# A change to a kernel

A Trainium2 kernel in raw Bass. Each change is traced through the code before it is run; then its result is given, and at the end why.

## The inputs

From the reference program:

~~~python
kernel_name = 'mk_conv_seq_d2_conv_nhwc512_r4_1cea1b'
~~~

The reference program's inputs, by name, type and shape:

~~~text
x: float32 [4, 16, 16, 128]
L0_conv_wf: float32 [128, 16]
L0_conv_bf: float32 [16]
L0_conv_wg: float32 [128, 16]
L0_conv_bg: float32 [16]
L0_conv_wh: float32 [128, 64]
L0_conv_bh: float32 [64]
L0_conv_wo: float32 [64, 128]
L0_conv_bo: float32 [128]
L0_conv_gamma: float32 [1]
L0_conv_wc: float32 [256, 128]
L0_conv_bc: float32 [128]
L0_conv_bn_scale: float32 [128]
L0_conv_bn_bias: float32 [128]
L0_conv_bn_mean: float32 [128]
L0_conv_bn_var: float32 [128]
L1_conv_w_q: float32 [128, 128]
L1_conv_b_q: float32 [128]
L1_conv_w_k: float32 [128, 128]
L1_conv_b_k: float32 [128]
L1_conv_w_v: float32 [128, 128]
L1_conv_b_v: float32 [128]
L1_conv_w_o: float32 [128, 128]
L1_conv_b_o: float32 [128]
~~~

## The kernel

This version passes the check below. Lines that stand in the diff are not repeated here, as marked.

~~~python
from contextlib import ExitStack
import numpy as np
import concourse.bass as bass
from concourse import mybir
ALU = mybir.AluOpType
ACT = mybir.ActivationFunctionType
F32 = mybir.dt.float32
AX = mybir.AxisListType
P = 128
B, H, W, C = 4, 16, 16, 128
N = H * W
T = N // P
D0 = C // 8
DH = C // 2
HEADS, D = 8, 16
HALF, J = 2, 4
G = C // D
I, E = 4, 2
PIX = N // HEADS
PH, PW = H // 2, W // 2
POOLED = PH * PW
PP = POOLED // HEADS
M = G * PP
# ... lines 24 to 30 stand in the diff
        "bn_bias": 1, "bn_mean": 1, "ident": P}
KV = 2 * E * D + D
LATE = {"wkv": G * KV, "wq": C, "wo1": C, "bq": I, "bk": M, "bv": D, "inv_count": POOLED, "bo1": 1}
def columns(fields):
    at, out = 0, {}
    for name, width in fields.items():
        out[name] = slice(at, at + width)
        at += width
    return out, at
def build(nc, first_d, x_d, prep_d, late_d, out_t):
    with ExitStack() as ctx:
        def sb(name, *shape):
            return ctx.enter_context(nc.sbuf_tensor(name, [P, *shape], F32))
        def bank(name):
            return ctx.enter_context(nc.psum_tensor(name, [P, 512], F32))
        def sem(name):
            return ctx.enter_context(nc.semaphore(name))
        at_f, n_f = columns(FIRST)
        at_p, n_p = columns(PREP)
        at_l, n_l = columns(LATE)
        first, prep, late = sb("first", n_f), sb("prep", n_p), sb("late", n_l)
        def f_(name, rows=slice(0, P)):
            return first[rows, at_f[name]]
        def p_(name, rows=slice(0, P)):
            return prep[rows, at_p[name]]
        def l_(name, rows=slice(0, P)):
            return late[rows, at_l[name]]
        ident = p_("ident")
        x_rest = sb("x_rest", B - 1, N)
        f = sb("f", B, N)
        g = sb("g", B, N)
# ... lines 62 to 74 stand in the diff
        q_raw = sb("q_raw", B, N)
        q_heads = sb("q_heads", B, HALF, I, PIX)
        k_rows = sb("k_rows", B, HALF, J, M)
        k_heads = sb("k_heads", B, HALF, E, J, M)
        v_t = sb("v_t", B, HEADS, M)
        v_heads = sb("v_heads", B, HEADS // 2, 2, VW)
        max1 = sb("max1", B, HALF, E * J)
        d1 = sb("d1", B, HALF, E * J, M)
        p1 = sb("p1", B, HALF, E * J * M)
        pt1 = sb("pt1", B, HALF, 4, P)
        rsum1 = sb("rsum1", B, HALF * E * J)
# ... lines 86 to 97 stand in the diff
        warm_clear, fg_clear, y_clear, k_clear, v_clear, v_ones = (
# ... lines 99 to 108 stand in the diff
            sem("kv_ps"), sem("k_biased"), sem("k_dve"), sem("k_act"), sem("vt_kept"), sem("v_ps_done"),
            sem("v_kept"))
        s1_ps, sub1_done, exp1_done, pt1_ps, pt1_kept, o_ps_done = (
            sem("s1_ps"), sem("sub1_done"), sem("exp1_done"), sem("pt1_ps"), sem("pt1_kept"), sem("o_ps_done"))
        o_kept, o_turned, res_ps, res_kept, stored = (sem("o_kept"), sem("o_turned"), sem("res_ps"),
                                                      sem("res_kept"), sem("stored"))
# ... lines 115 to 121 stand in the diff
        @block.sync
        def _(sp):
            sp.dma_start(first[:], first_d).then_inc(first_in, 16)
            sp.dma_start(prep[:], prep_d).then_inc(prep_in, 16)
            sp.dma_start(x_rest[:].rearrange("c b n -> c (b n)"), x_d).then_inc(x_in, 16)
            sp.dma_start(late[:], late_d).then_inc(late_in, 16)
            for b in range(B):
                sp.wait_ge(res_kept, b + 1)
                sp.dma_start(out_t[:, b * N:(b + 1) * N], res[:, b, :]).then_inc(stored, 16)
            sp.wait_ge(stored, 16 * B)
        @block.gpsimd
# ... lines 133 to 149 stand in the diff
            def project_fg(b):
# ... lines 151 to 158 stand in the diff
            def weights_2():
                pe.wait_ge(wow_kept, 1)
                mm(bk_y[:, w3_at], p_("wh_t", slice(0, DH)), wow[0:DH, :], start=True, stop=True)
                mm(bk_y[:, c_at], p_("wc1"), p_("bo"), start=True, stop=False)
                mm(bk_y[:, c_at], wow[0:DH, :], p_("bh", slice(0, DH)), start=False, stop=True).then_inc(w3_ps, 1)
# ... lines 164 to 207 stand in the diff
                    last = mm(bk_q[:, s * P:(s + 1) * P], pixels, l_("wq"), start=True, stop=True)
# ... lines 209 to 225 stand in the diff
            def scores_1(b, s):
                pe.wait_ge(q_kept, b + 1)
                pe.wait_ge(k_dve, b + 1)
                pe.wait_ge(k_act, b + 1)
                if b >= 1:
                    pe.wait_ge(pt1_kept, HALF * (b - 1) + s + 1)
                mm(bk_s1[s][:, :], q_heads[:, b, s].rearrange("c i p -> c (i p)"),
                   k_heads[:, b, s].rearrange("c e j m -> c (e j m)"), start=True, stop=True).then_inc(s1_ps, 1)
            def turn_1(b, s):
                pe.wait_ge(exp1_done, HALF * b + s + 1)
                for k in range(4):
                    last = turn(bk_s1[s][:, k * P:(k + 1) * P], p1[:, b, s, k * P:(k + 1) * P], ident)
# ... lines 238 to 244 stand in the diff
                    last = mm(o_ps[:, at:at + 2 * VW], pt1[:, b, s, k, :],
                              v_heads[:, b, s * 2 + k % 2].rearrange("m h v -> m (h v)"), start=True, stop=True)
# ... lines 247 to 255 stand in the diff
                    mm(bk_k[:, 0:P], warm[:], warm[:], start=True, stop=True)
# ... lines 257 to 322 stand in the diff
                    act.wait_ge(bn_ready, 1)
                sc.activation(y[:, b, 0:H, :].rearrange("c h w -> c (h w)"), bk_y[:, 0:N], ACT.Relu,
                              bias=bn_bias[:], scale=bn_scale[:]).then_inc(y_kept, 1)
            def keep_vt(b):
                act.wait_ge(kv_ps, b + 1)
                sc.copy(v_t[V0:V0 + D, b].rearrange("c h m -> c (h m)"), bk_k[V0:V0 + D, :]).then_inc(vt_kept, 1)
            def spread_keys(b):
                act.wait_ge(k_biased, b + 1)
                if b == 0:
                    act.wait_ge(k_clear, 1)
                for e, j in BLOCKS[:ACT_BLOCKS]:
                    last = sc.copy(*spread_block(b, e, j))
                last.then_inc(k_act, 1)
            def exp_1(b, s):
                act.wait_ge(sub1_done, HALF * b + s + 1)
                sc.activation(p1[:, b, s, :], d1[:, b, s].rearrange("n h m -> n (h m)"), ACT.Exp,
                              scale=1.0 / TEMP).then_inc(exp1_done, 1)
# ... lines 340 to 377 stand in the diff
            steps = [0]
            def step(ins):
# ... lines 380 to 395 stand in the diff
                    dve.wait_ge(y_clear, 1)
                v.tensor_reduce(xp_sum[:, b, :, 0:PW - 1], windows(y, b, 0, PW - 1, 3), AX.XY, ALU.add)
                step(v.tensor_reduce(xp_sum[:, b, :, PW - 1:PW], windows(y, b, PW - 1, 1, 2), AX.XY, ALU.add))
                v.tensor_tensor(xp[:, b, :], xp_sum[:, b].rearrange("c h w -> c (h w)"), l_("inv_count"),
                                ALU.mult).then_inc(pooled, 1)
            def turn_q(b):
                dve.wait_ge(q_ps, b + 1)
                v.transpose(q_raw[:, b, :], bk_q[:, 0:N]).then_inc(q_turned, 1)
            def bias_keys(b):
                dve.wait_ge(kv_ps, b + 1)
                step_k = v.tensor_tensor(
                    k_rows[0:V0, b].rearrange("c s j m -> c (s j) m"), bk_k[0:V0, :].rearrange("c (h m) -> c h m", m=M),
                    l_("bk", slice(0, V0)).unsqueeze(1).to_broadcast([V0, HEADS, M]), ALU.add)
                step_k.then_inc(k_biased, 1)
            def spread_keys(b):
                dve.wait_ge(k_biased, b + 1)
                if b == 0:
                    dve.wait_ge(k_clear, 1)
                for e, j in BLOCKS[ACT_BLOCKS:]:
                    last = v.tensor_copy(*spread_block(b, e, j))
                last.then_inc(k_dve, 1)
            def keep_v(b):
                dve.wait_ge(v_ps_done, b + 1)
                if b == 0:
# ... lines 420 to 426 stand in the diff
                dve.wait_ge(s1_ps, HALF * b + s + 1)
                sc1 = bk_s1[s][:].rearrange("n (h m) -> n h m", m=M)
# ... lines 429 to 490 stand in the diff
    return bass.AP(start.tensor, start.offset, [start.ap[0], (2 * W, PH), (2, n), (W, 3), (1, wide)])
_IN = ["first", "x_rest", "prep", "late"]
def packed(fields, given):
    at, n = columns(fields)
    out = np.zeros((P, n), np.float32)
    for name, a in given.items():
        out[:a.shape[0], at[name]] = a
    return out
def kernel(**inputs):
    import concourse.bacc as bacc
    from concourse.bass_utils import run_bass_kernel_spmd
    a = {k: np.asarray(v) for k, v in inputs.items()}
    l0 = {k[8:]: v for k, v in a.items() if k.startswith("L0_conv_")}
    l1 = {k[8:]: v for k, v in a.items() if k.startswith("L1_conv_")}
    def none(*shape):
        return np.zeros(shape, np.float32)
    def col(v):
        return v.reshape(-1, 1)
    sides = [np.array([3] * (n - 1) + [2]) for n in (PH, PW)]
    x_t = a["x"].reshape(B * N, C).T
    wk, wv = (l1[n].reshape(C, G, D) for n in ("w_k", "w_v"))
    bk = np.repeat(l1["b_k"].reshape(G, D).T, PP, 1)
    given = {
        "first": packed(FIRST, {
            "wfg": np.concatenate([l0["wf"], none(C, 32 - D0), l0["wg"]], 1), "bf": col(l0["bf"]),
            "bg": np.concatenate([none(32, 1), col(l0["bg"])]), "var": col(l0["bn_var"]), "x0": x_t[:, :N]}),
        "prep": packed(PREP, {
            "wo_t": l0["wo"].T, "wc1": l0["wc"][:C], "wc2": l0["wc"][C:], "wh_t": l0["wh"].T,
            "gamma": np.broadcast_to(l0["gamma"].reshape(1, 1), (P, 1)), "bc": col(l0["bc"]), "bo": col(l0["bo"]),
            "bh": col(l0["bh"]), "bn_scale": col(l0["bn_scale"]), "bn_bias": col(l0["bn_bias"]),
            "bn_mean": col(l0["bn_mean"]), "ident": np.eye(P, dtype=np.float32)}),
        "late": packed(LATE, {
            "wkv": np.concatenate([wk, none(C, G, D), none(C, G, D), wk, wv], 2).reshape(C, G * KV),
            "wq": l1["w_q"], "wo1": l1["w_o"], "bq": np.tile(l1["b_q"].reshape(I, E * D).T, (J, 1)),
            "bk": np.concatenate([bk, none(D, M), none(D, M), bk]),
            "bv": np.tile(np.repeat(l1["b_v"].reshape(G, D), PP, 0), (2, 1)),
            "inv_count": np.broadcast_to((1.0 / np.outer(*sides)).reshape(1, POOLED), (P, POOLED)),
            "bo1": col(l1["b_o"])}),
    }
    arrays = {**given, "x_rest": np.ascontiguousarray(x_t[:, N:])}
    nc = bacc.Bacc("TRN2", target_bir_lowering=False, num_devices=1)
    args = [nc.dram_tensor(f"in_{k}", arrays[k].shape, F32, kind="ExternalInput").ap() for k in _IN]
    out = nc.dram_tensor("out_t", (C, B * N), F32, kind="ExternalOutput").ap()
    build(nc, *args, out)
    r = run_bass_kernel_spmd(nc, [{f"in_{k}": arrays[k] for k in _IN}], core_ids=[0])
    return np.ascontiguousarray(r.results[0]["out_t"].T).reshape(B, H, W, C)
~~~

## The check

Each version is built for the chip and then run in the instruction-level simulator with its race detector on. The run must end, and the outputs must be finite and agree with the reference within bounds. A version can fail by a data race, a semaphore race, a deadlock, NaN or inf, wrong values, a read of memory that it has not written, or a refusal by the build. The simulator fills memory that was never written with NaN and refuses most reads of bytes that still belong to an earlier tile. The race detector takes semaphore waits and drains, with what follows from them, as order. Queue order serves between TensorE's matmuls and transposes, except in the row-tile case below; on another engine it does not order a compute instruction's write after an earlier compute instruction's read, whatever the distance. It also counts as data races, when nothing orders them, two engines on one PSUM bank and 32-partition quadrant, reads included; two matmuls from different row tiles of one tiling mode into one bank and quadrant; and two Pool instructions in which different Q7 cores both read or both write the same 16 partitions, the cores being counted from each operand's start partition. A wait on an engine's compute instruction covers its earlier compute instructions. Most reads of SBUF or PSUM bytes last written under another tensor's name are refused, padding included.

## Change 1, to the kernel above

~~~diff
--- before.py
+++ after.py
@@ -24,7 +24,7 @@
 Q = 32
 VW = D + 1
 EPS = 1e-3
-WARM = 8
+WARM = 5
 TEMP = float(np.sqrt(D))
 FIRST = {"wfg": 48, "bf": 1, "bg": 1, "var": 1, "x0": N}
 PREP = {"wo_t": DH, "wc1": C, "wc2": C, "wh_t": C, "gamma": 1, "bc": 1, "bo": 1, "bh": 1, "bn_scale": 1,
@@ -62,13 +62,13 @@
         wow = sb("wow", C)
         w3 = sb("w3", C)
         wsum = sb("wsum", C)
-        var_eps, std, rstd, bn_scale, bn_const, bn_mid, bn_bias = (
-            sb(n, 1) for n in ("var_eps", "std", "rstd", "bn_scale", "bn_const", "bn_mid", "bn_bias"))
+        var_eps, neg_half, rstd, bn_scale, bn_const, bn_mid, bn_bias = (
+            sb(n, 1) for n in ("var_eps", "neg_half", "rstd", "bn_scale", "bn_const", "bn_mid", "bn_bias"))
         val0 = sb("val0", B, T, C)
         nmax0, sum0, rsum0 = sb("nmax0", B, T), sb("sum0", B, T), sb("rsum0", B, T)
         p0 = sb("p0", B, T, N)
         p0n = sb("p0n", B, T, N)
-        pt0 = sb("pt0", B, T, N)
+        pt0 = sb("pt0", B, T, T, P)
         y = sb("y", B, H + 1, W)
         xp_sum = sb("xp_sum", B, PH, PW)
         xp = sb("xp", B, POOLED)
@@ -86,12 +86,13 @@
         o_rows = sb("o_rows", B, HALF, J, E, D)
         o_cols = sb("o_cols", B, N)
         res = sb("res", B, N)
-        warm = sb("warm", P)
-        bk_fg, bk_s0, bk_pt0, bk_y = bank("bk_fg"), bank("bk_s0"), bank("bk_pt0"), bank("bk_y")
-        bk_q, bk_s1a, bk_s1b, bk_k = bank("bk_q"), bank("bk_s1a"), bank("bk_s1b"), bank("bk_k")
-        bk_s1 = [bk_s1a, bk_s1b]
+        warm, warm_exp = sb("warm", P), sb("warm_exp", 1)
+        bk_fg, bk_y, bk_q, bk_k = bank("bk_fg"), bank("bk_y"), bank("bk_q"), bank("bk_k")
+        bk_s0 = [bank("bk_s0a"), bank("bk_s0b")]
+        bk_s1 = [bank("bk_s1a"), bank("bk_s1b")]
         wow_at, w3_at, c_at = slice(0, C), slice(C, 2 * C), slice(2 * C, 2 * C + 1)
-        v_ps = bk_y[:, 448:512]
+        v0_ps = bk_y[:, 0:T * C]
+        v1_ps = bk_y[:, 448:512]
         o_ps = bk_q[:, 0:HALF * E * J * VW]
         V0 = 2 * E * D
         first_in, x_in, prep_in, late_in = sem("first_in"), sem("x_in"), sem("prep_in"), sem("late_in")
@@ -99,10 +100,11 @@
             sem("warm_clear"), sem("fg_clear"), sem("y_clear"), sem("k_clear"), sem("v_clear"), sem("v_ones"))
         wsum_made, wow_ps, wow_kept, w3_ps, w3_kept, c_kept = (
             sem("wsum_made"), sem("wow_ps"), sem("wow_kept"), sem("w3_ps"), sem("w3_kept"), sem("c_kept"))
-        var_ready, std_ready, bn_ready, dve_step = (sem("var_ready"), sem("std_ready"), sem("bn_ready"),
-                                                    sem("dve_step"))
-        fg_ps, f_kept, g_kept, v0_ps, v0_kept = sem("fg_ps"), sem("f_kept"), sem("g_kept"), sem("v0_ps"), sem("v0_kept")
-        s0_ps, max0_ready, exp0_done, p0_ready = sem("s0_ps"), sem("max0_ready"), sem("exp0_done"), sem("p0_ready")
+        rstd_inputs, rstd_ready, bn_ready, dve_step = sem("rstd_inputs"), sem("rstd_ready"), sem("bn_ready"), sem("dve_step")
+        fg_ps, f_kept, g_dve, g_act = sem("fg_ps"), sem("f_kept"), sem("g_dve"), sem("g_act")
+        v0_done, v0_kept = sem("v0_done"), sem("v0_kept")
+        s0_ps, max0_ready, exp0_done = sem("s0_ps"), sem("max0_ready"), sem("exp0_done")
+        rsum0_ready, p0_dve, p0_pool = sem("rsum0_ready"), sem("p0_dve"), sem("p0_pool")
         pt0_ps, pt0_kept, y_ps, y_kept = sem("pt0_ps"), sem("pt0_kept"), sem("y_ps"), sem("y_kept")
         pooled, q_ps, q_turned, q_kept = sem("pooled"), sem("q_ps"), sem("q_turned"), sem("q_kept")
         kv_ps, k_biased, k_dve, k_act, vt_kept, v_ps_done, v_kept = (
@@ -115,7 +117,8 @@
         def image(b):
             return f_("x0") if b == 0 else x_rest[:, b - 1, :]
         BLOCKS = [(e, j) for e in range(E) for j in range(J)]
-        ACT_BLOCKS = 5
+        ACT_BLOCKS = 4
+        DVE_IMAGES = 1
         def spread_block(b, e, j):
             return (k_heads[j * Q:(j + 1) * Q, b, :, e, j, :], k_rows[e * Q:(e + 1) * Q, b, :, j, :])
         block = ctx.enter_context(nc.Block())
@@ -133,17 +136,36 @@
         def _(pool):
             nc.gpsimd.memset(f[:], 0.0).then_inc(fg_clear, 1)
             nc.gpsimd.memset(g[:], 0.0).then_inc(fg_clear, 1)
+            nc.gpsimd.memset(neg_half[:], -0.5).then_inc(rstd_inputs, 1)
+            pool.wait_ge(first_in, 16)
+            nc.gpsimd.tensor_scalar(var_eps[:], f_("var"), EPS, None, ALU.add).then_inc(rstd_inputs, 1)
+            pool.wait_ge(rstd_inputs, 2)
+            nc.gpsimd.tensor_tensor(rstd[:], var_eps[:], neg_half[:], ALU.pow).then_inc(rstd_ready, 1)
             pool.wait_ge(prep_in, 16)
             nc.gpsimd.tensor_tensor(wsum[:], p_("wc1"), p_("wc2"), ALU.add).then_inc(wsum_made, 1)
             nc.gpsimd.memset(y[:, :, H, :], 0.0).then_inc(y_clear, 1)
+            nc.gpsimd.memset(k_heads[:], 0.0).then_inc(k_clear, 1)
             nc.gpsimd.memset(v_heads[:], 0.0).then_inc(v_clear, 1)
-            nc.gpsimd.memset(k_heads[:], 0.0).then_inc(k_clear, 1)
-            pool.wait_ge(late_in, 16)
-            bias = l_("bq").unsqueeze(1).unsqueeze(3).to_broadcast([P, HALF, I, PIX])
-            for b in range(B):
+            pool.wait_ge(v_clear, 1)
+            for s in range(2):
+                nc.gpsimd.memset(v_heads[64 * s:64 * s + 64, :, :, s, D:VW], 1.0).then_inc(v_ones, 1)
+            pool.wait_ge(v_ones, 2)
+            def norm_0(b, t):
+                pool.wait_ge(rsum0_ready, T * (b - DVE_IMAGES) + t + 1)
+                nc.gpsimd.tensor_tensor(p0n[:, b, t, :], p0[:, b, t, :], rsum0[:, b, t:t + 1].to_broadcast([P, N]),
+                                        ALU.mult).then_inc(p0_pool, 1)
+            def bias_q(b):
+                if b == 0:
+                    pool.wait_ge(late_in, 16)
                 pool.wait_ge(q_turned, b + 1)
                 nc.gpsimd.tensor_tensor(q_heads[:, b], q_raw[:, b, :].rearrange("c (s i p) -> c s i p", s=HALF, i=I),
-                                        bias, ALU.add).then_inc(q_kept, 1)
+                                        l_("bq").unsqueeze(1).unsqueeze(3).to_broadcast([P, HALF, I, PIX]),
+                                        ALU.add).then_inc(q_kept, 1)
+            for b in range(B):
+                if b + 1 < B:
+                    norm_0(b + 1, 0)
+                    norm_0(b + 1, 1)
+                bias_q(b)
         @block.tensor
         def _(pe):
             mm, turn = nc.tensor.matmul, nc.tensor.transpose
@@ -151,8 +173,14 @@
                 pe.wait_ge(x_in if b else first_in, 16)
                 if b >= 1:
                     pe.wait_ge(f_kept, b)
-                    pe.wait_ge(g_kept, b)
+                    wait_g(b)
+                if b >= 3:
+                    pe.wait_ge(res_kept, b - 2)
                 mm(bk_fg[0:48, 0:N], f_("wfg"), image(b), start=True, stop=True).then_inc(fg_ps, 1)
+            def wait_g(images):
+                pe.wait_ge(g_dve, min(images, DVE_IMAGES))
+                if images > DVE_IMAGES:
+                    pe.wait_ge(g_act, images - DVE_IMAGES)
             def weights_1():
                 pe.wait_ge(prep_in, 16)
                 mm(bk_y[0:DH, wow_at], p_("wo_t"), p_("wc1"), start=True, stop=True).then_inc(wow_ps, 1)
@@ -164,44 +192,48 @@
             def values_0(b):
                 if b == 0:
                     pe.wait_ge(w3_kept, 1)
+                    pe.wait_ge(c_kept, 1)
                 else:
-                    pe.wait_ge(pt0_kept, b)
+                    pe.wait_ge(y_kept, b)
                 for t in range(T):
-                    last = mm(bk_pt0[:, t * C:(t + 1) * C], image(b)[:, t * P:(t + 1) * P], w3[:], start=True, stop=True)
-                last.then_inc(v0_ps, 1)
-            def scores_0(b):
-                if b == 0:
-                    pe.wait_ge(fg_clear, 2)
-                pe.wait_ge(f_kept, b + 1)
-                pe.wait_ge(g_kept, b + 1)
-                if b >= 1:
-                    pe.wait_ge(exp0_done, T * b)
-                for t in range(T):
-                    last = mm(bk_s0[:, t * N:(t + 1) * N], g[:, b, t * P:(t + 1) * P], f[:, b, :], start=True, stop=True)
-                last.then_inc(s0_ps, 1)
-            def turn_0(b):
-                pe.wait_ge(v0_kept, b + 1)
-                for t in range(T):
-                    pe.wait_ge(p0_ready, T * b + t + 1)
-                    for m in range(T):
-                        last = turn(bk_pt0[:, m * N + t * P:m * N + (t + 1) * P], p0n[:, b, t, m * P:(m + 1) * P], ident)
+                    last = mm(v0_ps[:, t * C:(t + 1) * C], image(b)[:, t * P:(t + 1) * P], w3[:], start=True, stop=True)
+                last.then_inc(v0_done, 1)
+            def scores_0(b, t):
+                if t == 0:
+                    if b == 0:
+                        pe.wait_ge(fg_clear, 2)
+                    pe.wait_ge(f_kept, b + 1)
+                    wait_g(b + 1)
+                if b >= 1:
+                    pe.wait_ge(pt0_kept, T * (b - 1) + t + 1)
+                mm(bk_s0[t][:, 0:N], g[:, b, t * P:(t + 1) * P], f[:, b, :], start=True, stop=True).then_inc(s0_ps, 1)
+            def turn_0(b, t):
+                if b == 0:
+                    pe.wait_ge(prep_in, 16)
+                if b < DVE_IMAGES:
+                    pe.wait_ge(p0_dve, T * b + t + 1)
+                else:
+                    pe.wait_ge(p0_pool, T * (b - DVE_IMAGES) + t + 1)
+                for m in range(T):
+                    last = turn(bk_s0[t][:, m * P:(m + 1) * P], p0n[:, b, t, m * P:(m + 1) * P], ident)
                 last.then_inc(pt0_ps, 1)
             def conv_0(b):
                 if b == 0:
                     pe.wait_ge(wsum_made, 1)
-                    pe.wait_ge(c_kept, 1)
                 else:
                     pe.wait_ge(v_kept, 2 * b)
+                pe.wait_ge(v0_kept, b + 1)
                 mm(bk_y[:, 0:N], wsum[:], image(b), start=True, stop=False)
-                pe.wait_ge(pt0_kept, b + 1)
+                pe.wait_ge(pt0_kept, T * (b + 1))
                 for m in range(T):
-                    last = mm(bk_y[:, 0:N], val0[:, b, m, :], pt0[:, b, m, :], start=False, stop=(m == T - 1))
+                    last = mm(bk_y[:, 0:N].rearrange("c (t n) -> c t n", t=T), val0[:, b, m, :], pt0[:, b, :, m, :],
+                              start=False, stop=(m == T - 1))
                 last.then_inc(y_ps, 1)
             def queries(b):
                 if b == 0:
                     pe.wait_ge(late_in, 16)
-                if b >= 2:
-                    pe.wait_ge(o_kept, b - 1)
+                if b >= 1:
+                    pe.wait_ge(o_kept, HALF * b)
                 pe.wait_ge(y_kept, b + 1)
                 for s in range(HALF):
                     pixels = y[:, b, s * H // 2:(s + 1) * H // 2, :].rearrange("c h w -> c (h w)")
@@ -209,17 +241,19 @@
                 last.then_inc(q_ps, 1)
             def keys_values(b):
                 pe.wait_ge(pooled, b + 1)
-                if b >= 2:
-                    pe.wait_ge(res_kept, b - 1)
+                if b >= 1:
+                    pe.wait_ge(k_biased, b)
+                    pe.wait_ge(vt_kept, b)
                 out = bk_k[0:KV, :].rearrange("c (h g p) -> c h g p", h=HEADS, g=G)
                 for gk in range(G):
                     last = mm(out[:, :, gk, :], l_("wkv")[:, gk * KV:(gk + 1) * KV], xp[:, b, :], start=True, stop=True)
                 last.then_inc(kv_ps, 1)
             def turn_values(b):
                 pe.wait_ge(vt_kept, b + 1)
+                pe.wait_ge(v0_kept, min(b + 2, B))
                 pe.wait_ge(y_kept, b + 1)
                 for k in range(HEADS // 2):
-                    last = turn(v_ps[:, k * D:(k + 1) * D],
+                    last = turn(v1_ps[:, k * D:(k + 1) * D],
                                 v_t[V0:V0 + D, b, 2 * k:2 * k + 2, :].rearrange("c h m -> c (h m)"),
                                 ident[V0:V0 + D, V0:V0 + D])
                 last.then_inc(v_ps_done, 1)
@@ -238,7 +272,7 @@
                 last.then_inc(pt1_ps, 1)
             def attend_1(b, s):
                 pe.wait_ge(v_kept, 2 * (b + 1))
-                pe.wait_ge(q_turned, min(b + 2, B))
+                pe.wait_ge(q_turned, b + 1)
                 pe.wait_ge(pt1_kept, HALF * b + s + 1)
                 for k in range(4):
                     at = (s * 4 + k) * 2 * VW
@@ -247,9 +281,11 @@
                 last.then_inc(o_ps_done, 1)
             def conv_1(b):
                 pe.wait_ge(o_turned, b + 1)
-                pe.wait_ge(k_biased, min(b + 2, B))
-                pe.wait_ge(vt_kept, min(b + 2, B))
-                mm(bk_k[:, 0:N], l_("wo1"), o_cols[:, b, :], start=True, stop=True).then_inc(res_ps, 1)
+                pe.wait_ge(f_kept, min(b + 3, B))
+                wait_g(min(b + 3, B))
+                if b >= 1:
+                    pe.wait_ge(res_kept, b)
+                mm(bk_fg[:, 0:N], l_("wo1"), o_cols[:, b, :], start=True, stop=True).then_inc(res_ps, 1)
             def warm_up():
                 pe.wait_ge(warm_clear, 1)
                 for _ in range(WARM):
@@ -257,66 +293,63 @@
             warm_up()
             project_fg(0)
             weights_1()
-            scores_0(0)
+            scores_0(0, 0)
+            scores_0(0, 1)
             weights_2()
+            values_0(0)
+            turn_0(0, 0)
+            turn_0(0, 1)
             project_fg(1)
-            values_0(0)
-            scores_0(1)
-            turn_0(0)
             conv_0(0)
+            scores_0(1, 0)
+            scores_0(1, 1)
             values_0(1)
             for b in range(B):
                 queries(b)
-                if b >= 1:
-                    turn_1(b - 1, 0)
-                    turn_1(b - 1, 1)
-                else:
+                keys_values(b)
+                turn_values(b)
+                if b >= 1:
+                    conv_1(b - 1)
+                if b + 1 < B:
+                    turn_0(b + 1, 0)
+                    turn_0(b + 1, 1)
+                scores_1(b, 0)
+                if b + 2 < B:
                     project_fg(b + 2)
-                if b + 1 < B:
-                    turn_0(b + 1)
-                keys_values(b)
-                if b >= 1:
-                    attend_1(b - 1, 0)
-                    attend_1(b - 1, 1)
-                if b + 2 < B:
-                    scores_0(b + 2)
-                turn_values(b)
-                scores_1(b, 0)
                 scores_1(b, 1)
-                if b >= 1:
-                    conv_1(b - 1)
                 if b + 1 < B:
                     conv_0(b + 1)
-                if b + 2 < B:
+                turn_1(b, 0)
+                if b + 2 < B:
+                    scores_0(b + 2, 0)
+                    scores_0(b + 2, 1)
                     values_0(b + 2)
-                if b + 3 < B:
-                    project_fg(b + 3)
-            turn_1(B - 1, 0)
-            turn_1(B - 1, 1)
-            attend_1(B - 1, 0)
-            attend_1(B - 1, 1)
+                turn_1(b, 1)
+                attend_1(b, 0)
+                attend_1(b, 1)
             conv_1(B - 1)
         @block.scalar
         def _(act):
             sc = nc.scalar
-            def keep_fg(b):
+            def keep_f(b):
                 act.wait_ge(fg_ps, b + 1)
                 if b == 0:
                     act.wait_ge(fg_clear, 2)
                 sc.activation(f[0:D0, b, :], bk_fg[0:D0, 0:N], ACT.Identity, bias=f_("bf", slice(0, D0))).then_inc(f_kept, 1)
+            def keep_g(b):
+                act.wait_ge(fg_ps, b + 1)
                 sc.activation(g[0:D0, b, :], bk_fg[32:32 + D0, 0:N], ACT.Identity,
-                              bias=f_("bg", slice(32, 32 + D0))).then_inc(g_kept, 1)
+                              bias=f_("bg", slice(32, 32 + D0))).then_inc(g_act, 1)
             def keep_v0(b):
-                act.wait_ge(v0_ps, b + 1)
-                sc.copy(val0[:, b].rearrange("m t c -> m (t c)"), bk_pt0[:, 0:N]).then_inc(v0_kept, 1)
-            def exp_0(b):
-                act.wait_ge(max0_ready, b + 1)
-                for t in range(T):
-                    sc.activation(p0[:, b, t, :], bk_s0[:, t * N:(t + 1) * N], ACT.Exp, bias=nmax0[:, b, t:t + 1],
-                                  scale=1.0, accum_out=sum0[:, b, t:t + 1]).then_inc(exp0_done, 1)
-            def keep_pt0(b):
-                act.wait_ge(pt0_ps, b + 1)
-                sc.copy(pt0[:, b].rearrange("m t n -> m (t n)"), bk_pt0[:, :]).then_inc(pt0_kept, 1)
+                act.wait_ge(v0_done, b + 1)
+                sc.copy(val0[:, b].rearrange("m t c -> m (t c)"), v0_ps).then_inc(v0_kept, 1)
+            def exp_0(b, t):
+                act.wait_ge(max0_ready, T * b + t + 1)
+                sc.activation(p0[:, b, t, :], bk_s0[t][:, 0:N], ACT.Exp, bias=nmax0[:, b, t:t + 1],
+                              scale=1.0, accum_out=sum0[:, b, t:t + 1]).then_inc(exp0_done, 1)
+            def keep_pt0(b, t):
+                act.wait_ge(pt0_ps, T * b + t + 1)
+                sc.copy(pt0[:, b, t].rearrange("m k n -> m (k n)"), bk_s0[t][:, 0:N]).then_inc(pt0_kept, 1)
             def norm_relu(b):
                 act.wait_ge(y_ps, b + 1)
                 if b == 0:
@@ -340,38 +373,41 @@
             def keep_pt1(b, s):
                 act.wait_ge(pt1_ps, HALF * b + s + 1)
                 sc.copy(pt1[:, b, s].rearrange("m k n -> m (k n)"), bk_s1[s][:, :]).then_inc(pt1_kept, 1)
-            act.wait_ge(var_ready, 1)
-            sc.activation(std[:], var_eps[:], ACT.Sqrt).then_inc(std_ready, 1)
-            keep_fg(0)
-            exp_0(0)
-            keep_fg(1)
+            act.wait_ge(warm_clear, 1)
+            sc.activation(warm_exp[:], warm[:, 0:1], ACT.Exp)
+            keep_f(0)
+            exp_0(0, 0)
+            exp_0(0, 1)
             keep_v0(0)
-            exp_0(1)
-            keep_pt0(0)
+            keep_pt0(0, 0)
+            keep_pt0(0, 1)
+            keep_f(1)
+            keep_g(1)
             norm_relu(0)
+            exp_0(1, 0)
+            exp_0(1, 1)
             keep_v0(1)
             for b in range(B):
-                if b >= 1:
-                    keep_pt1(b - 1, 0)
-                    keep_pt1(b - 1, 1)
-                else:
-                    keep_fg(b + 2)
-                if b + 1 < B:
-                    keep_pt0(b + 1)
                 keep_vt(b)
                 spread_keys(b)
-                if b + 2 < B:
-                    exp_0(b + 2)
+                if b + 1 < B:
+                    keep_pt0(b + 1, 0)
+                    keep_pt0(b + 1, 1)
+                if b + 2 < B:
+                    keep_f(b + 2)
                 exp_1(b, 0)
+                if b + 2 < B:
+                    keep_g(b + 2)
+                if b + 1 < B:
+                    norm_relu(b + 1)
                 exp_1(b, 1)
-                if b + 1 < B:
-                    norm_relu(b + 1)
-                if b + 2 < B:
+                keep_pt1(b, 0)
+                if b + 2 < B:
+                    exp_0(b + 2, 0)
+                keep_pt1(b, 1)
+                if b + 2 < B:
+                    exp_0(b + 2, 1)
                     keep_v0(b + 2)
-                if b + 3 < B:
-                    keep_fg(b + 3)
-            keep_pt1(B - 1, 0)
-            keep_pt1(B - 1, 1)
         @block.vector
         def _(dve):
             v = nc.vector
@@ -380,16 +416,23 @@
                 steps[0] += 1
                 ins.then_inc(dve_step, 1)
                 dve.wait_ge(dve_step, steps[0])
-            def max_0(b):
-                dve.wait_ge(s0_ps, b + 1)
-                v.tensor_reduce(nmax0[:, b, :], bk_s0[:].rearrange("n (t m) -> n t m", t=T), AX.X, ALU.max,
-                                negate=True).then_inc(max0_ready, 1)
-            def norm_0(b):
-                dve.wait_ge(exp0_done, T * (b + 1))
-                step(v.reciprocal(rsum0[:, b, :], sum0[:, b, :]))
-                for t in range(T):
-                    v.tensor_scalar(p0n[:, b, t, :], p0[:, b, t, :], rsum0[:, b, t:t + 1], None,
-                                    ALU.mult).then_inc(p0_ready, 1)
+            def keep_g(b):
+                dve.wait_ge(fg_ps, b + 1)
+                if b == 0:
+                    dve.wait_ge(fg_clear, 2)
+                v.tensor_scalar(g[0:D0, b, :], bk_fg[32:32 + D0, 0:N], f_("bg", slice(32, 32 + D0)), None,
+                                ALU.add).then_inc(g_dve, 1)
+            def max_0(b, t):
+                dve.wait_ge(s0_ps, T * b + t + 1)
+                v.tensor_reduce(nmax0[:, b, t:t + 1], bk_s0[t][:, 0:N], AX.X, ALU.max, negate=True).then_inc(max0_ready, 1)
+            def norm_0(b, t):
+                dve.wait_ge(exp0_done, T * b + t + 1)
+                step(v.reciprocal(rsum0[:, b, t:t + 1], sum0[:, b, t:t + 1]))
+                v.tensor_scalar(p0n[:, b, t, :], p0[:, b, t, :], rsum0[:, b, t:t + 1], None,
+                                ALU.mult).then_inc(p0_dve, 1)
+            def rsum_0(b, t):
+                dve.wait_ge(exp0_done, T * b + t + 1)
+                v.reciprocal(rsum0[:, b, t:t + 1], sum0[:, b, t:t + 1]).then_inc(rsum0_ready, 1)
             def pool_1(b):
                 dve.wait_ge(y_kept, b + 1)
                 if b == 0:
@@ -420,7 +463,7 @@
                     dve.wait_ge(v_ones, 2)
                 for s in range(2):
                     r = slice(64 * s, 64 * s + 64)
-                    v.tensor_tensor(v_heads[r, b, :, s, 0:D], v_ps[r, :].rearrange("m (k v) -> m k v", v=D),
+                    v.tensor_tensor(v_heads[r, b, :, s, 0:D], v1_ps[r, :].rearrange("m (k v) -> m k v", v=D),
                                     l_("bv", r).unsqueeze(1).to_broadcast([64, HEADS // 2, D]),
                                     ALU.add).then_inc(v_kept, 1)
             def max_sub_1(b, s):
@@ -429,62 +472,67 @@
                 step(v.tensor_reduce(max1[:, b, s, :], sc1, AX.X, ALU.max))
                 v.tensor_tensor(d1[:, b, s], sc1, max1[:, b, s, :].unsqueeze(2).to_broadcast([P, E * J, M]),
                                 ALU.subtract).then_inc(sub1_done, 1)
-            def norm_1(b):
-                dve.wait_ge(o_ps_done, HALF * (b + 1))
+            def norm_1(b, s):
+                dve.wait_ge(o_ps_done, HALF * b + s + 1)
+                if s == 0:
+                    dve.wait_ge(o_ps_done, HALF * (b + 1))
                 o = o_ps.rearrange("n (s e j v) -> n s e j v", s=HALF, e=E, j=J)
+                if s == 0:
+                    step(v.reciprocal(rsum1[:, b, :], o_ps.rearrange("n (h v) -> n h v", v=VW)[:, :, D]))
                 r = rsum1[:, b, :].rearrange("n (s e j) -> n s e j", s=HALF, e=E)
-                step(v.reciprocal(rsum1[:, b, :], o_ps.rearrange("n (h v) -> n h v", v=VW)[:, :, D]))
-                for s in range(HALF):
-                    ins = v.tensor_tensor(o_rows[:, b, s].rearrange("n j e v -> n e j v"), o[:, s, :, :, 0:D],
-                                          r[:, s].unsqueeze(3).to_broadcast([P, E, J, D]), ALU.mult)
-                ins.then_inc(o_kept, 1)
-                dve.wait_ge(o_kept, b + 1)
+                v.tensor_tensor(o_rows[:, b, s].rearrange("n j e v -> n e j v"), o[:, s, :, :, 0:D],
+                                r[:, s].unsqueeze(3).to_broadcast([P, E, J, D]), ALU.mult).then_inc(o_kept, 1)
+            def turn_o(b):
+                dve.wait_ge(o_kept, HALF * (b + 1))
                 v.transpose(o_cols[:, b, :], o_rows[:, b].rearrange("n s j e v -> n (s j e v)")).then_inc(o_turned, 1)
             def result(b):
                 dve.wait_ge(res_ps, b + 1)
-                v.scalar_tensor_tensor(out=res[:, b, :], in0=bk_k[:, 0:N], scalar=l_("bo1"),
+                v.scalar_tensor_tensor(out=res[:, b, :], in0=bk_fg[:, 0:N], scalar=l_("bo1"),
                                        in1=y[:, b, 0:H, :].rearrange("c h w -> c (h w)"), op0=ALU.add,
                                        op1=ALU.add).then_inc(res_kept, 1)
             v.memset(warm[:], 0.0).then_inc(warm_clear, 1)
-            dve.wait_ge(first_in, 16)
-            v.tensor_scalar(var_eps[:], f_("var"), EPS, None, ALU.add).then_inc(var_ready, 1)
-            dve.wait_ge(prep_in, 16)
+            keep_g(0)
             dve.wait_ge(wow_ps, 1)
             v.tensor_copy(wow[0:DH, :], bk_y[0:DH, wow_at]).then_inc(wow_kept, 1)
-            max_0(0)
+            dve.wait_ge(prep_in, 16)
+            dve.wait_ge(rstd_ready, 1)
+            v.tensor_tensor(bn_scale[:], rstd[:], p_("bn_scale"), ALU.mult)
+            max_0(0, 0)
+            max_0(0, 1)
             dve.wait_ge(w3_ps, 1)
             v.tensor_scalar(w3[:], bk_y[:, w3_at], p_("gamma"), None, ALU.mult).then_inc(w3_kept, 1)
-            norm_0(0)
             v.tensor_scalar(bn_const[:], bk_y[:, c_at], p_("gamma"), p_("bc"), ALU.mult, ALU.add).then_inc(c_kept, 1)
-            dve.wait_ge(std_ready, 1)
-            step(v.reciprocal(rstd[:], std[:]))
-            v.tensor_tensor(bn_scale[:], rstd[:], p_("bn_scale"), ALU.mult)
+            norm_0(0, 0)
+            norm_0(0, 1)
             dve.wait_ge(c_kept, 1)
             step(v.tensor_tensor(bn_mid[:], bn_const[:], p_("bn_mean"), ALU.subtract))
             v.tensor_scalar(bn_bias[:], bn_mid[:], bn_scale[:], p_("bn_bias"), ALU.mult, ALU.add).then_inc(bn_ready, 1)
-            dve.wait_ge(v_clear, 1)
-            for s in range(2):
-                v.memset(v_heads[64 * s:64 * s + 64, :, :, s, D:VW], 1.0).then_inc(v_ones, 1)
-            max_0(1)
-            norm_0(1)
+            max_0(1, 0)
             dve.wait_ge(late_in, 16)
             for b in range(B):
                 pool_1(b)
+                if b + 1 < B:
+                    max_0(b + 1, 1)
+                    rsum_0(b + 1, 0)
+                if b >= 1:
+                    norm_1(b - 1, 0)
+                    norm_1(b - 1, 1)
+                    turn_o(b - 1)
                 turn_q(b)
+                if b + 1 < B:
+                    rsum_0(b + 1, 1)
                 bias_keys(b)
                 spread_keys(b)
-                if b + 2 < B:
-                    max_0(b + 2)
+                if b >= 1:
+                    result(b - 1)
                 keep_v(b)
-                if b >= 1:
-                    norm_1(b - 1)
                 max_sub_1(b, 0)
                 max_sub_1(b, 1)
-                if b >= 1:
-                    result(b - 1)
-                if b + 2 < B:
-                    norm_0(b + 2)
-            norm_1(B - 1)
+                if b + 2 < B:
+                    max_0(b + 2, 0)
+            norm_1(B - 1, 0)
+            norm_1(B - 1, 1)
+            turn_o(B - 1)
             result(B - 1)
 def windows(y, b, at, n, wide):
     start = y[:, b, 0, 2 * at:2 * at + 1]
~~~

### Trace

1. The diff in order:
 - Constants: WARM 8 to 5.
 - Buffers: `std` becomes `neg_half`; `pt0` becomes [B,T,T,P]; `warm_exp` is new.
 - Banks: `bk_s0` becomes two banks, `bk_pt0` goes, and `v0_ps` is laid on `bk_y[:, 0:256]`.
 - Semaphores: `g_kept` splits into `g_dve`/`g_act`, and `p0_ready` into `p0_dve`/`p0_pool`. `rstd_inputs`, `rstd_ready` and `rsum0_ready` are new.
 - Pool: takes rstd, the `v_ones` memsets and `norm_0` for images 1 to 3.
 - PE: steps are split by t and reordered; `conv_1` moves from `bk_k` to `bk_fg`.
 - ACT and DVE: lists are reordered; `norm_1`/`turn_o` are split.

2. Banks: fg, y, q, k, s0a, s0b, s1a, s1b make 8 of 2 KiB, all of PSUM. `pt0` keeps its byte count; the new SBUF columns are a few bytes.

3. Pool head. `neg_half` and `var_eps` each raise `rstd_inputs`; `pool.wait_ge(rstd_inputs, 2)` precedes the `ALU.pow` that reads both. Operands are SBUF fp32, so no PSUM rule is met. The Trainium skill does not say whether GpSimd's tensor_tensor takes pow; this stays a small risk. DVE reads `rstd` after `rstd_ready`. `bn_scale` carries no increment of its own, but `dve.wait_ge(c_kept, 1)` waits on a later DVE instruction and so covers it before `bn_bias` reads it. `bn_ready` covers it for ACT.

4. Do the `v_ones` memsets race with `memset(v_heads[:])`? The s=1 memset starts at partition 64, so cores 0–3 write what cores 4–7 cleared. `pool.wait_ge(v_clear, 1)` stands between, and the two ones-memsets touch disjoint partitions. `pool.wait_ge(v_ones, 2)` orders later Pool work after them. DVE's `keep_v` at b=0 waits `v_ones` 2.

5. `bk_fg`. `project_fg(0)` writes partitions 0–47. ACT reads 0–15 and DVE reads 32–47, which are different quadrants, so the two readers do not collide. The next writers:
 - project(1): f_kept 1, g_dve 1.
 - project(2): f_kept 2, g_dve 1, g_act 1.
 - conv_1(0), loop b=1: f_kept 3, g_act 2, so after image 2's readers.
 - project(3): res_kept 1, after `result(0)`.
 - conv_1(1): f_kept 4, g_act 3, res_kept 1.
 - conv_1(2): res_kept 2. conv_1(3): res_kept 3.
 Every reader is waited for. The DVE `keep_g(0)` waits `fg_clear` 2; ACT's `keep_g(1)` follows `keep_f(0)`, whose wait on `fg_clear` 2 stands in ACT's own stream.

6. `bk_s0[t]`. Chain for (b,t): scores, max_0, exp_0 (max0_ready), then reciprocal, norm, turn_0, keep_pt0, and scores(b+1,t) after pt0_kept 2b+t+1. turn_0 overwrites only after p0_dve or p0_pool, which follow exp_0 through exp0_done. Counts: max_0 runs (0,0),(0,1),(1,0),(1,1),(2,0),(2,1)…, the same order as scores and exp. rsum_0(1,0) raises rsum0_ready to 1, matching Pool's `T*(b-DVE_IMAGES)+t+1` = 1. For (3,1) it is 6, after six rsum_0 calls. turn_0(3,1) asks p0_pool 6, which is the last norm.

7. `bk_y`, now shared by values, y and the turned v.
 - weights_1 is read by the `wow` copy, and weights_2 waits wow_kept.
 - values_0(0) waits w3_kept and c_kept, so both DVE reads end first.
 - conv_0(0) waits v0_kept 1; values_0(1) waits y_kept 1.
 - turn_values(0): v0_kept 2, y_kept 1. conv_0(1): v_kept 2, v0_kept 2.
 - values_0(2): y_kept 2. turn_values(1): v0_kept 3. conv_0(2): v_kept 4.
 - turn_values(2): v0_kept min(4,4), y_kept 3. conv_0(3): v_kept 6. turn_values(3): y_kept 4.
 Does a start=True clear an open group? conv_0's three matmuls stand together on PE with only waits between, so nothing touches the bits.

8. The conv_0 layout: keep_pt0 stores block k of `bk_s0[t]` as `pt0[:, b, t, k, :]`, the transpose of p0n's m=k columns. The rhs `pt0[:, b, :, m, :]` is [128, 2, 128] over (t, n), and the output is viewed the same way. Value block m of `val0` pairs with it. The numbers stay the same.

9. `bk_q` and `bk_k`. queries(b≥1) waits o_kept 2b, two increments per image. attend_1 waits q_turned b+1, so turn_q's read has ended. norm_1(b,0) waits o_ps_done 2(b+1), so attend_1(b,1) is not writing while it reads. The reciprocal is stepped, so norm_1(b,1) reads a finished rsum1; turn_o waits both o_kept. keys_values(b≥1) waits k_biased b and vt_kept b. ACT reads `bk_k` at 64–79 and DVE at 0–63, in separate quadrants.

10. Deadlock, start-up. PE stands at turn_0(0,0) for p0_dve 1. DVE reaches norm_0(0,0) after w3 and bn_const, whose weights_2 came earlier on PE. ACT needs only max_0(0,·) and values_0(0). conv_0(0) then needs pt0_kept 2, and ACT's keep_pt0 pair precedes keep_f(1). project_fg(1) precedes conv_0(0) on PE, so ACT's keep_f(1), keep_g(1), norm_relu(0) resolve. bn_ready follows norm_0(0,1). exp_0(1,1) waits max_0(1,1), which follows pool_1(0) on y_kept 1, already raised by ACT.

11. Deadlock, b=0. DVE rsum_0(1,1) follows turn_q(0), which needs queries(0) only. Pool then does norms (1,0), (1,1) and bias_q(0). PE's turn_0(1,·) precedes scores_1(0,0), whose q_kept comes after the norms; no circle. ACT's keep_f(2) needs project_fg(2), issued after scores_1(0,0), which needs k_act; ACT did spread_keys earlier. norm_relu(1) needs conv_0(1), issued before turn_1(0,0), with v_kept 2 from keep_v(0).

12. Deadlock, b=1 and last. project_fg(3) needs res_kept 1: DVE does result(0) after spread_keys(1) and before keep_v(1). Its conv_1(0) follows turn_values(1) on PE, which needs vt_kept 2 and v0_kept 3. ACT's keep_v0(2) waits exp_0(2,1), hence max_0(2,1), which follows pool_1(1) on DVE. That needs y_kept 2, from norm_relu(1) earlier on ACT. At b=3 turn_0, project_fg and conv_0 are skipped, and conv_1(3) waits o_turned 4 from the DVE tail. It drains.

13. Remaining new reads. `warm_exp` reads `warm` after warm_clear and is never read itself. Pool's norm reads p0 through rsum0_ready, which follows exp0_done. SBUF results carry b, so no write follows an earlier read in one slot. The stretches of code not printed cannot be checked for removed names such as `g_kept` or `v_ps`; the verdict rests on the printed lines.

14. No fault is left standing. The riskiest new access is `conv_1` in `bk_fg`, interleaved with project_fg(2) and (3); `pe.wait_ge(f_kept, min(b + 3, B))`, `wait_g(min(b + 3, B))` and `pe.wait_ge(res_kept, b - 2)` close it. Next is pow on Pool, where a refusal would be a build matter. The forecast is that this version passes.

Verdict before the run: it passes the check (chance of passing: 88 in 100).

### Result

The version passed the check.

## Why change 1 passed

A near version failed with a data race:

~~~text
RaceCondition: Serialization hazard (Pool instruction with Q7 core 0 writing SBUF partitions 64-79 then Pool instruction with Q7 core 4 writing SBUF partitions 64-79): the earlier instruction is Pool instruction #16 and engine Pool is only synchronized with Pool instructions through #14 when the current instruction issues; two Q7 cores both reading, or both writing, the same 16 SBUF partitions at the same time can corrupt data and hang the Pool engine (seen on trn2 hardware). Make the Pool engine wait for the earlier instruction's completion before it issues the current one.
Earlier instruction:
[cut]
~~~

From that version to this one:

~~~diff
--- before.py
+++ after.py
@@ -150,5 +150,5 @@
             for s in range(2):
                 nc.gpsimd.memset(v_heads[64 * s:64 * s + 64, :, :, s, D:VW], 1.0).then_inc(v_ones, 1)
-            pool.wait_ge(late_in, 16)
+            pool.wait_ge(v_ones, 2)
             def norm_0(b, t):
                 pool.wait_ge(rsum0_ready, T * (b - DVE_IMAGES) + t + 1)
@@ -156,4 +156,6 @@
                                         ALU.mult).then_inc(p0_pool, 1)
             def bias_q(b):
+                if b == 0:
+                    pool.wait_ge(late_in, 16)
                 pool.wait_ge(q_turned, b + 1)
                 nc.gpsimd.tensor_tensor(q_heads[:, b], q_raw[:, b, :].rearrange("c (s i p) -> c s i p", s=HALF, i=I),
~~~

The place that could most easily break is the Pool queue after the ones-memsets. `nc.gpsimd.memset(v_heads[64 * s:64 * s + 64, :, :, s, D:VW], 1.0)` with s=1 starts at partition 64, so core 0 writes partitions 64–79. `norm_0` starts at partition 0, so in it core 4 writes 64–79 of `p0n`. The bytes differ, but the message's rule concerns the partitions: two Q7 cores both writing the same 16 need a completion wait between the instructions. The GpSimd page also says consecutive Pool instructions are no barrier between cores.

The passing version has `pool.wait_ge(v_ones, 2)` there. Each memset adds 1, so 2 means both have completed.

The near version had `pool.wait_ge(late_in, 16)` in that place, which is a wait on a DMA. The following `rsum0_ready` wait is on DVE work that does not depend on those memsets. Pool was therefore synchronized only through #14 when #16 was still open. The part of the message that names the pair is cut, but of the Pool writes only the s=1 memset starts at partition 64, and the next Pool instruction after it is the first `norm_0`.

The earlier crossing, the zero memset of `v_heads` (core 4 on 64–79) before the s=1 memset (core 0), is kept by `pool.wait_ge(v_clear, 1)`.

The trace in hindsight. Step 4 decided it: it counted the cores from start partition 64 and closed the later work with `pool.wait_ge(v_ones, 2)`. It did not name `norm_0` as the next writer of those partitions.

One statement is false, in step 13 (below). The recounts hold: `rsum0_ready` and `p0_pool` reach 6 at image 3, and `conv_1(1)` asks `f_kept` 4, `g_act` 3 and `res_kept` 1.

Step 3 left open whether Pool takes `ALU.pow`; the pass shows the build and simulator accept it, and a chip run is not run. Step 13 says that stretches of code are not printed and cannot be checked for removed names such as `g_kept` or `v_ps`; that is false, since every marked gap stands in the diff, and after the change neither name is used any more.

To carry over. When memsets or other work starting at a nonzero partition move onto Pool, count the Q7 cores from each operand's start partition and check that the next Pool instruction on those partitions follows a wait or an explicit drain that covers the earlier one's completion, not merely a wait on a DMA or on another engine's work that does not depend on it.
